# A change to a kernel

A Trainium2 kernel in raw Bass. Each change is traced through the code before it is run; then its result is given, and at the end why.

## The inputs

From the reference program:

~~~python
kernel_name = 'mk_flamingo_gated_d4_seqx_r4_de1ee5'
~~~

The reference program's inputs, by name, type and shape:

~~~text
x: float32 [8, 256, 256]
ctx_1024: float32 [8, 256, 256]
mask_Bx1xSxS2_ik1: int32 [8, 1, 256, 256]
g_xattn: float32 [4]
g_ffn: float32 [4]
L0_ffn_routing_token: float32 [256]
L0_ffn_light_gamma: float32 [256]
L0_ffn_light_w1: float32 [256, 128]
L0_ffn_light_b1: float32 [128]
L0_ffn_light_w2: float32 [128, 256]
L0_ffn_light_b2: float32 [256]
L0_ffn_heavy_gamma: float32 [256]
L0_ffn_heavy_w1: float32 [256, 1024]
L0_ffn_heavy_b1: float32 [1024]
L0_ffn_heavy_w2: float32 [1024, 256]
L0_ffn_heavy_b2: float32 [256]
L1_xattn_Wq: float32 [256, 256]
L1_xattn_bq: float32 [256]
L1_xattn_Wk: float32 [256, 256]
L1_xattn_bk: float32 [256]
L1_xattn_Wv: float32 [256, 256]
L1_xattn_bv: float32 [256]
L1_xattn_Wo: float32 [256, 256]
L1_xattn_bo: float32 [256]
L1_ffn_Wr: float32 [256, 8]
L1_ffn_W1: float32 [8, 256, 1024]
L1_ffn_b1: float32 [8, 1024]
L1_ffn_W2: float32 [8, 1024, 256]
L1_ffn_b2: float32 [8, 256]
L2_xattn_W_q: float32 [256, 256]
L2_xattn_W_k: float32 [256, 256]
L2_xattn_W_v: float32 [256, 256]
L2_xattn_W_o: float32 [256, 256]
L2_xattn_b_o: float32 [256]
L2_ffn_norm_weight: float32 [256]
L2_ffn_gate_w: float32 [8, 256]
L2_ffn_w1: float32 [8, 512, 256]
L2_ffn_b1: float32 [8, 512]
L2_ffn_w2: float32 [8, 256, 512]
L2_ffn_b2: float32 [8, 256]
L3_xattn_Wq: float32 [256, 256]
L3_xattn_bq: float32 [256]
L3_xattn_Wkv: float32 [256, 512]
L3_xattn_bkv: float32 [512]
L3_xattn_Wo: float32 [256, 256]
L3_xattn_bo: float32 [256]
L3_ffn_w1: float32 [1024, 256]
L3_ffn_conv_w: float32 [1024, 1, 3]
L3_ffn_conv_b: float32 [1024]
L3_ffn_w2: float32 [256, 1024]
~~~

## The kernel

This version passes the check below. Parts that the changes do not touch are left out, as marked.

~~~python
from contextlib import ExitStack
import numpy as np
import concourse.bass as bass
from concourse import mybir
F32 = mybir.dt.float32
F32R = mybir.dt.float32r
BF16 = mybir.dt.bfloat16
I32 = mybir.dt.int32
U32 = mybir.dt.uint32
ALU = mybir.AluOpType
ACT = mybir.ActivationFunctionType
AX = mybir.AxisListType
ds = bass.ds
P = 128
B, S, D = 8, 256, 256
HEADS, DH = 16, 16
T = B * S
TILES = T // P
KC = D // P
GROUPS = T // 512
PAIRS = HEADS // 2
STEPS = B * PAIRS
QUADS = STEPS // 2
LAYERS = 4
EXPERTS = 8
SCALE = 1.0 / DH ** 0.5
LN_EPS = 1e-5
RMS_EPS = 1e-6
STACK = 3 * DH + 1
MAXROW = 3 * DH
SLOTS = 3
KEY, TIMES_V, BACK = 4, 5, 6
PROJ_IN = {1: 48, 2: 80, 3: 128}
MASKED = -2.0 ** 100
MAGIC = 1.5 * 2.0 ** 23
NJ = {0: 9, 1: 8, 2: 4}
NT = 2 * T // P + EXPERTS - 1
RING = 4096
W0 = KC * 9 * P + 9 * D
FED = {0: T // P, 1: 2 * T // P, 2: 2 * T // P, 3: T // P}
AHEAD = 8
CUTS = 4
SPLITS = 2 * CUTS + EXPERTS - 2
ROUTE = 14
RMS = (1, 5)
BY_GROUP = (0, 4, 6)
RMS_AT = 10
OUT = {0: B, 1: B, 2: B, 3: B}
Q3P = 9
H3 = 1024
NJ3 = H3 // P
CONV_PE, CONV_DVE = (0, 2, 3, 4, 5), (1, 6, 7)
SILU = (0, 2, 1, 3, 4, 5, 6, 7)
COLS = {}
def _columns():
    at = 0
    for name, n in [("gate", 8), ("bq1", 2), ("bk1", 2), ("bq3", 2), ("bk3", 2), ("gamma_l", 2), ("gamma_h", 2),
                    ("b1_0", 9), ("norm_w", 2), ("conv_w", 24), ("conv_b", 8),
                    ("low", 1), ("low16", 1), ("expert16", 1), ("part", 1)]:
        COLS[name] = (at, n)
        at += n
    return at
NCOL = _columns()
def build(nc, io, upto=8):
    ctx = ExitStack()
    with ctx:
        def sb(name, shape, dt=F32, stack=ctx):
            return stack.enter_context(nc.sbuf_tensor(name, shape, dt))
        def sem(name, n=None):
            if n is None:
                return ctx.enter_context(nc.semaphore(name))
            return [ctx.enter_context(nc.semaphore(f"{name}{i}")) for i in range(n)]
        x_res = sb("x_res", [P, TILES, D])
        wide = sb("wide", [P, KC * T])
        xnT = wide[:].rearrange("p (c t) -> p c t", c=KC)
        onat = wide[:].rearrange("p (t d) -> p t d", t=TILES)
        xng = sb("xng", [P, 2, 4, D])
        wslot = sb("wslot", [P, 2, 4096])
        wslots = wslot[:].rearrange("p s n -> p (s n)")
        wproj = sb("wproj", [P, 4, KC, D])
        ident = sb("ident", [P, P])
        bar = sb("bar", [P, P], BF16)
        ones = sb("ones", [P, P])
        ones_r = sb("ones_r", [2, P], F32R)
        nm = sb("nm", [P, 2, P])
        cols = sb("cols", [P, NCOL])
        tg = sb("tg", [P, 8])
        st6 = sb("st6", [P, TILES, 6])
        mv = sb("mv", [P, TILES, 2])
        sml = sb("sml", [P, 12, TILES])
        s1 = sb("s1", [P, TILES])
        bvb = sb("bvb", [P, D])
        bo_f = sb("bo_f", [2, D])
        bo_s = sb("bo_s", [2, D], F32R)
        wg = sb("wg", [P, KC, EXPERTS])
        gt = sb("gt", [P, 16, TILES])
        eq = sb("eq", [P, 2, TILES, 8])
        picked = sb("picked", [P, TILES, 8])
        scan = sb("scan", [P, 2, TILES, 8])
        escan = sb("escan", [P, 4, 8])
        posf = sb("posf", [P, 2, TILES])
        pos = sb("pos", [P, 2, TILES], U32)
        tile_e = sb("tile_e", [P, 3, NT])
        table = sb("table", [1, 2, NT], I32)
        upto_e = sb("upto_e", [1, 8], I32)
        is_e = sb("is_e", [P, NT], F32R)
        iotas = sb("iotas", [P, P])
        tri = sb("tri", [P, P])
        zero = sb("zero", [P, 1])
        yo = sb("yo", [P, 2, D])
        q3 = sb("q3", [P, 8])
        def col(name, i=0, parts=P):
            return cols[0:parts, COLS[name][0] + i:COLS[name][0] + i + 1]
        at = ExitStack()
        stack = sb("stack", [P, SLOTS, 2, PAIRS, S], F32R, at)
        k_parts = sb("k_parts", [P, 2, 2, KC, 512], F32R, at)
        q_parts = sb("q_parts", [P, 2, 2, KC, 512], F32R, at)
        vpad = sb("vpad", [P, TILES, HEADS * (DH + 1) + 16], F32, at)
        mt = sb("mt", [8, 4, P], F32R, at)
        probs = sb("probs", [P, 4, 512], F32, at)
        pvs = sb("pvs", [P, 2, 256], F32, at)
        rc = sb("rc", [P, 2, 2, 4], F32, at)
        def k_hi(g):
            return k_parts[:, g % 2, 0]
        def k_lo(g):
            return k_parts[:, g % 2, 1]
        def q_lo(g):
            return q_parts[:, g % 2, 0]
        def q_hi(g):
            return q_parts[:, g % 2, 1]
        def v_heads(t, n):
            return vpad[:, t:t + n, 0:HEADS * (DH + 1)].rearrange("p t (h d) -> p t h d", d=DH + 1)
        oTs = probs
        at.close()
        ft = ExitStack()
        xn2f = sb("xn2f", [P, 2, 4, D], F32, ft)
        f0 = ExitStack()
        w0h = sb("w0h", [P, W0], F32R, f0)
        w0l = sb("w0l", [P, W0], F32R, f0)
        x0h = sb("x0h", [P, KC, T], F32R, f0)
        x0l = sb("x0l", [P, KC, T], F32R, f0)
        h0f = sb("h0f", [P, 2, 512], F32, f0)
        h0h = sb("h0h", [P, 3, 512], F32R, f0)
        h0l = sb("h0l", [P, 3, 512], F32R, f0)
        b2f = sb("b2f", [2, 2, D], F32, f0)
        b2h = sb("b2h", [2, 2, D], F32R, f0)
        b2s = sb("b2s", [2, 2, D], F32R, f0)
        f0.close()
        f3 = ExitStack()
        nT = sb("nT", [P, KC, T], BF16, f3)
        bcast = sb("bcast", [P, GROUPS, 512], F32, f3)
        hid = sb("hid", [P, 2, NJ3, 512], F32, f3)
        act3 = sb("act3", [P, 2, NJ3, 512], F32, f3)
        n2 = sb("n2", [P, NJ3, 512], BF16, f3)
        q3g = sb("q3g", [P, 2, 4, 4], F32, f3)
        amx = sb("amx", [P, 512], F32, f3)
        f3.close()
        ft.close()
        fs = ExitStack()
        whi = sb("whi", [P, 2, RING], F32R, fs)
        wlo = sb("wlo", [P, 2, RING], F32R, fs)
        xn2 = sb("xn2", [P, 2, 4, D], F32, fs)
        rs = ExitStack()
        lgT = sb("lgT", [8, 512], F32, rs)
        rs.close()
        of_e = sb("of_e", [P, 4, P], F32R, fs)
        xg = sb("xg", [P, 2, D], F32, fs)
        xh = sb("xh", [P, 2, KC, P], F32R, fs)
        xl = sb("xl", [P, 2, KC, P], F32R, fs)
        hn = sb("hn", [P, 8 * P], F32, fs)
        hh = sb("hh", [P, 8, P], F32R, fs)
        hl = sb("hl", [P, 8, P], F32R, fs)
        b1f = sb("b1f", [P, 8 * P], F32, fs)
        b1s = sb("b1s", [P, 8 * P], F32R, fs)
        b2g = sb("b2g", [P, D], F32, fs)
        b2t = sb("b2t", [P, D], F32R, fs)
        tile_of = sb("tile_of", [P, 2, TILES], F32, fs)
        row_of = sb("row_of", [P, 2, TILES], F32, fs)
        ids = sb("ids", [P, 2 * TILES, 2 * AHEAD], BF16, fs)
        idx = sb("idx", [P, AHEAD], U32, fs)
        fs.close()
        in_row = wide[:, 2048:4096].bitcast(BF16).rearrange("p (j n) -> p j n", n=P)
        def tile_in(i, p):
            if isinstance(i, int) and 2 <= i < AHEAD:
                return wide[:, T - (AHEAD - i) * D:T - (AHEAD - i - 1) * D]
            return xg[:, p]
        bh = hn[:].bitcast(F32R)
        lgs, mx8, ix8 = (hn[:, r * P:(r + 1) * P].bitcast(F32 if r < 2 else U32).rearrange("p (t e) -> p t e", e=8)
                         for r in range(3))
        w1q = wslot[:, 0, 2048:2048 + KC * H3 // 2].bitcast(BF16).rearrange("p (c h) -> p c h", c=KC)
        w2q = wslot[:, 1, 2048:2048 + NJ3 * D // 2].bitcast(BF16).rearrange("p (j d) -> p j d", d=D)
        diag = lambda j, tap: wslot[:, (3 * j + tap) // 8, 3072 + (3 * j + tap) % 8 * P:3072 + ((3 * j + tap) % 8 + 1) * P]
        yg = wslots.rearrange("p (r d) -> p r d", d=D)
        stage_i = wproj[:].rearrange("p w c n -> p (w c n)").bitcast(I32).rearrange("p (b m n) -> p b m n", b=2, m=2)
        mask_b = wslots[:, 4096:8192].bitcast(BF16).rearrange("p (b m n) -> p b m n", b=B, m=2)
        v_in = wslots[:, 0:4096].rearrange("p (t d) -> p t d", d=D)
        probs2 = xng[:].rearrange("p a t d -> p (a t d)").rearrange("p (n q) -> p n q", q=512)
        def probs_at(t, h):
            return probs[:, 2 * (t % 2) + h, :] if t % 4 < 2 else probs2[:, 2 * (t % 2) + h, :]
# ... lines 200 to 204 left out
        parts = nc.dram_tensor("qk_parts", (2, 2, 2 * DH, PAIRS, T), F32, kind="Internal").ap()
        PS = ctx.enter_context(nc.psum_tensor("PS", [P, 8, 512], F32))
# ... lines 207 to 219 left out
        k_out, q_out = sem("k_out", 2), sem("q_out", 2)
        stack_in = sem("stack_in", SLOTS)
        mt_done, row_in = sem("mt_done"), sem("row_in", 4)
        nat_mm, max_done = sem("nat_mm"), sem("max_done")
        maxT_mm = sem("maxT_mm")
        sc_mm, exp_done = sem("sc_mm"), sem("exp_done")
        pv_mm, pv_done = sem("pv_mm"), sem("pv_done")
        oT_mm, rc_done, o_done = sem("oT_mm"), sem("rc_done"), sem("o_done")
        mask_in, mask_done = sem("mask_in", 2), sem("mask_done")
# ... lines 229 to 263 left out
        def stored(out, l, g):
            n = GROUPS * l + g
            return out[n % 2], 32 * (n // 2 + 1)
# ... lines 267 to 276 left out
        def _(sp):
# ... lines 278 to 287 left out
            def store_k(l, g):
                sp.wait_ge(khi_done, GROUPS * l + g + 1)
                sp.wait_ge(klo_done, GROUPS * l + g + 1)
                for r, part in enumerate((k_hi(g), k_lo(g))):
                    sp.dma_start(rows_of(1, r, g), part.bitcast(F32)).then_inc(k_out[g % 2], 16)
# ... lines 293 to 297 left out
            def load_proj(l):
                sp.wait_ge(xo_done[l - 1], B)
# ... lines 300 to 304 left out
            for l in lo_l:
# ... lines 306 to 344 left out
                if l == 0:
                    for b in range(2, B):
                        sp.wait_ge(mask_done, b - 1)
                        load_mask(b)
                if l == 0:
                    sp.wait_ge(v_done, GROUPS)
                    sp.dma_start(wslots[:, 0:KC * NJ[0] * P].rearrange("p (c h) -> p c h", c=KC),
                                 io["W1_0"].rearrange("(c p) h -> p c h", p=P)).then_inc(w0_in, 16)
                    sp.wait_ge(sc_mm, 2 * PAIRS)
                    sp.dma_start(wslots[:, KC * NJ[0] * P:W0].rearrange("p (j d) -> p j d", d=D),
                                 io["W2_0"].rearrange("(j p) d -> p j d", p=P)).then_inc(w0_in, 16)
                    sp.wait_ge(padded, 2)
                    sp.dma_start(xs.rearrange("(i p) d -> p i d", p=P), yo[:, 0:1, :].broadcast_to([P, NT, D])
                                 ).then_inc(xs_zeroed, 16)
                if not ffn(l):
                    continue
                if l == 0:
                    sp.wait_ge(xo_done[0], B)
                    sp.dma_start(b2f[:], io["b2_0"]).then_inc(bias_in, 16)
                    for g in range(GROUPS):
                        load_ctx(g)
                    load_proj(1)
                if l in (1, 2):
                    sp.wait_ge(xo_done[l], B)
                    sp.dma_start(b1f[:, 0:NJ[l] * P], io[f"b1_{l}"]).then_inc(bias_in, 16)
                    sp.dma_start(b2g[:], io[f"b2_{l}"]).then_inc(bias_in, 16)
                    for g in range(GROUPS):
                        sp.wait_ge(xn_ready, GROUPS * (2 * l + 1) + g + 1)
                        sp.dma_start(xt[g * 512:(g + 1) * 512, :].rearrange("(t p) d -> p t d", p=P), xn_slot(2 * l + 1, g)
                                     ).then_inc(xt_out, 16)
                    n0 = NT * (l - 1)
                    def load_tile(i, p):
                        sp.wait_ge(xg_mm, n0 + i - AHEAD + 1 if isinstance(i, int) and i < AHEAD + 2 else n0 + i - 1)
                        sp.dma_start(xg[:, p], xs[ds(P * i, P), :]).then_inc(xg_in[p], 16)
                    def store_tile(i, p):
                        sp.wait_ge(yo_done, n0 + i + 1)
                        sp.dma_start(ys[ds(P * i, P), :], yo[:, p]).then_inc(ys_out[p], 16)
                    for i in range(AHEAD - 3):
                        store_tile(i, i % 2)
                    sp.wait_ge(scattered, 16 * FED[l] * l)
                    for i in range(AHEAD, AHEAD + 2):
                        load_tile(i, i % 2)
                        store_tile(i - 3, (i - 3) % 2)
                    sp.wait_ge(xg_mm, n0 + AHEAD)
                    for g in range(GROUPS):
                        i = AHEAD + 2 + g
                        load_tile(i, i % 2)
                        load_ctx(g)
                        store_tile(i - 3, (i - 3) % 2)
                    with sp.Fori(0, (NT - AHEAD - 3 - GROUPS) // 2) as k:
                        for q in range(2):
                            load_tile(2 * k + q + AHEAD + 2 + GROUPS, q)
                            store_tile(2 * k + q + AHEAD - 1 + GROUPS, (q + 1) % 2)
                    load_tile(NT - 1, 0)
                    load_proj(l + 1)
                    for i in range(NT - 4, NT):
                        store_tile(i, i % 2)
            if upto == 8:
                for g in range(GROUPS):
                    sp.wait_ge(y_done[3], 4 * (g + 1))
                    sp.dma_start(io["out"].rearrange("(t p) d -> p t d", p=P)[:, 4 * g:4 * g + 4, :],
                                 x_res[:, 4 * g:4 * g + 4, :]).then_inc(out_done, 16)
                sp.wait_ge(out_done, 16 * GROUPS)
            else:
                if upto % 2:
                    sp.wait_ge(xo_done[upto // 2], OUT[upto // 2])
                else:
                    sp.wait_ge(*ln_ready(upto // 2, upto))
                sp.dma_start(io["out"].rearrange("(t p) d -> p t d", p=P), x_res[:]).then_inc(out_done, 16)
                sp.wait_ge(out_done, 16)
        @block.gpsimd
        def _(pool):
            nc.gpsimd.memset(zero[:], 0.0).then_inc(padded, 1)
            nc.gpsimd.memset(yo[:], 0.0).then_inc(padded, 1)
            def pad_v():
                nc.gpsimd.memset(v_heads(0, TILES)[:, :, :, DH:DH + 1], 1.0).then_inc(padded, 1)
                nc.gpsimd.memset(vpad[:, :, HEADS * (DH + 1):], 0.0).then_inc(padded, 1)
            pad_v()
            def load_expert(l, e):
                slot, h = e % 2, NJ[l] * P
                nc.gpsimd.dma_start(wslot[:, slot, 0:KC * h].rearrange("p (c h) -> p c h", c=KC),
                                    io[f"W1_{l}"][e * D:(e + 1) * D, :].rearrange("(c p) h -> p c h", p=P)
                                    ).then_inc(w_in[slot], 16)
                nc.gpsimd.dma_start(wslot[:, slot, KC * h:2 * KC * h].rearrange("p (j d) -> p j d", d=D),
                                    io[f"W2_{l}"][e * h:(e + 1) * h, :].rearrange("(j p) d -> p j d", p=P)
                                    ).then_inc(w_in[slot], 16)
            def load_stack(l, b, at):
                of, h = (1, 0)[at // 2], at % 2
                if at == 0 and b >= SLOTS:
                    pool.wait_ge(sc_mm, 2 * STEPS * l + 2 * PAIRS * (b - SLOTS + 1))
                if at == 0 and b < SLOTS:
                    nc.gpsimd.dma_start(stack[MAXROW:MAXROW + 65:64, b % SLOTS, 1].rearrange("p c n -> p (c n)"),
                                        io["ones_rows"]).then_inc(stack_in[b % SLOTS], 16)
                pool.wait_ge(*stored((q_out, k_out)[of], l, b // 2))
                rows = lambda r, n: stack[64 * h + DH * r:64 * h + DH * (r + n), b % SLOTS, of]
                part = parts[of, h][:, :, b * S:(b + 1) * S]
                first, both = (0, 1) if of else (2, 0)
                nc.gpsimd.dma_start(rows(first, 1), part[0:DH]).then_inc(stack_in[b % SLOTS], 16)
                nc.gpsimd.dma_start(rows(both, 2), part).then_inc(stack_in[b % SLOTS], 16)
            def put_rows(l, n):
                j, c, b = QUADS * l + n, 2 * n % PAIRS, 2 * n // PAIRS
                pool.wait_ge(mt_done, j + 1)
                nc.gpsimd.dma_start(stack[MAXROW:MAXROW + 65:64, b % SLOTS, 0, c:c + 2, :].rearrange("p c n -> p (c n)"),
                                    mt[:, j % 4, :]).then_inc(row_in[j % 4], 16)
            for l in lo_l:
                if l:
                    pool.wait_ge(*fed(l - 1))
                    pad_v()
                if l in (1, 2) and ffn(l):
                    if l == 1:
                        pool.wait_ge(y_mm[0], GROUPS * NJ[0])
                        pool.wait_ge(sc_mm, 2 * STEPS)
                    else:
                        pool.wait_ge(y_done[1], FED[1])
                    for e in range(2):
                        load_expert(l, e)
                if l == 0:
                    def make_mask(b):
                        pool.wait_ge(mask_in[b % 2], 32 * (b // 2 + 1))
                        nc.gpsimd.tensor_scalar(mask_b[:, b], stage_i[:, b % 2], 0.0, None, ALU.is_equal
                                                ).then_inc(mask_done, 1)
                    for g in range(GROUPS):
                        pool.wait_ge(khi_done, g + 1)
                        if g >= 2:
                            pool.wait_ge(*stored(k_out, 0, g - 2))
                        nc.gpsimd.tensor_tensor(k_lo(g), ctx_at(g), k_hi(g).bitcast(F32), ALU.subtract
                                                ).then_inc(klo_done, 1)
                        if g < 2:
                            make_mask(g)
                    for at in range(4):
                        load_stack(0, 0, at)
                    pool.wait_ge(v0_in, 16)
                    for g in range(GROUPS):
                        nc.gpsimd.tensor_copy(v_heads(4 * g, 4)[:, :, :, 0:DH],
                                              v_in[:, 4 * g:4 * g + 4, :].rearrange("p t (h d) -> p t h d", d=DH)
                                              ).then_inc(v_done, 1)
                else:
                    for at in range(4):
                        load_stack(l, 0, at)
                load_stack(l, 1, 0)
                for n in range(QUADS):
                    if l == 0 and n % 2 == 1 and n // 2 + 2 < B:
                        make_mask(n // 2 + 2)
                    put_rows(l, n)
                    if (n + 5) // 4 < B:
                        load_stack(l, (n + 5) // 4, (n + 1) % 4)
                if l == 3 and ffn(3):
                    pool.wait_ge(o_done, QUADS * 4)
                    for j, c in enumerate(CONV_PE):
                        for tap in range(3):
                            nc.gpsimd.tensor_scalar(diag(j, tap), ident[:], col("conv_w", tap * NJ3 + c), None, ALU.mult
                                                    ).then_inc(diag_done, 1)
                if l == 0 and ffn(0):
                    pool.wait_ge(w0_in, 32)
                    w1 = wslots[:, 0:KC * NJ[0] * P].rearrange("p (c h) -> p c h", c=KC)
                    for c in range(KC):
                        nc.gpsimd.tensor_scalar(w1[:, c, 0:P], w1[:, c, 0:P], col("gamma_l", c), None, ALU.mult
                                                ).then_inc(w0_scaled, 1)
                        nc.gpsimd.tensor_scalar(w1[:, c, P:], w1[:, c, P:], col("gamma_h", c), None, ALU.mult
                                                ).then_inc(w0_scaled, 1)
                    for w in range(2):
                        pool.wait_ge(w0h_done, w + 1)
                        at = slice(w * W0 // 2, (w + 1) * W0 // 2)
                        nc.gpsimd.tensor_tensor(w0l[:, at], wslots[:, at], w0h[:, at].bitcast(F32), ALU.subtract
                                                ).then_inc(w0l_done, 1)
                if l in (1, 2) and ffn(l):
                    n = 2 * KC * NJ[l] * P
                    def split(e):
                        slot = e % 2
                        w, wh, wl = wslot[:, slot, 0:n], whi[:, slot, 0:n], wlo[:, slot, 0:n]
                        pool.wait_ge(tiles_done, pool.value_load(upto_e[0:1, e - 2:e - 1], min_val=1, max_val=2 * NT + 2))
                        pool.wait_ge(w_in[slot], 32 * (EXPERTS // 2 * (l - 1) + e // 2 + 1))
                        nc.gpsimd.tensor_tensor(wh, w, zero[:].broadcast_to([P, n]), ALU.add).then_inc(split_hi, 1)
                        pool.wait_ge(split_hi, SPLITS * (l - 1) + 2 * CUTS + e - 1)
                        nc.gpsimd.tensor_tensor(wl, w, wh.bitcast(F32), ALU.subtract).then_inc(split_done, 1)
                    def reload(e):
                        if e + 2 < EXPERTS:
                            pool.wait_ge(split_done, EXPERTS * (l - 1) + e + 1)
                            load_expert(l, e + 2)
                    pool.wait_ge(placed, l)
                    if l == 1:
                        pool.wait_ge(xs_zeroed, 16)
                    else:
                        pool.wait_ge(xg_in[0], 16 * ((NT + 1) // 2 - AHEAD // 2))
                        pool.wait_ge(xg_in[1], 16 * (NT // 2 - AHEAD // 2))
                    for t in range(TILES):
                        if t == 5:
                            pool.wait_ge(idx_done, l)
                            pool.wait_ge(xt_out, 16 * GROUPS * l)
                            for i in range(AHEAD):
                                nc.gpsimd.indirect_dma_start(tile_in(i, i % 2), None, xt,
                                                             bass.IndirectOffsetOnAxis(idx[:, i:i + 1], 0)
                                                             ).then_inc(xq_in[i if i < 2 else 1 + i // 2], 16)
                        for m in range(2):
                            nc.gpsimd.indirect_dma_start(xs, bass.IndirectOffsetOnAxis(pos[:, m, t:t + 1], 0),
                                                         xn_slot(2 * l + 1, t // 4)[:, t % 4, :], None
                                                         ).then_inc(scattered, 16)
                    pool.wait_ge(tables, l)
                    for e in range(2):
                        reload(e)
                    for e in range(2, EXPERTS):
                        split(e)
                        reload(e)
                    pool.wait_ge(split_done, EXPERTS * l)
                    pool.wait_ge(ys_out[0], 16 * ((NT + 1) // 2) * l)
                    pool.wait_ge(ys_out[1], 16 * (NT // 2) * l)
                    for k in range(FED[l]):
                        if k >= 8:
                            pool.wait_ge(y_done[l], k - 7)
                        nc.gpsimd.indirect_dma_start(yg[:, k, :], None, ys,
                                                     bass.IndirectOffsetOnAxis(pos[:, k % 2, k // 2:k // 2 + 1], 0)
                                                     ).then_inc(yg_in[k % 8], 16)
        @block.tensor
        def _(pe):
            pe.wait_ge(const_in, 32)
            def transposes(u, g):
                pe.wait_ge(xn_ready, GROUPS * u + g + 1)
                at = xT_bank(u, g)
                same = [n for n in range(g) if xT_bank(u, n) == at]
                if same:
                    pe.wait_ge(*((x0l_done, same[-1] + 1) if u == 1 else (xT_done, GROUPS * (u - 1) + same[-1] + 1)))
                for c in range(KC):
                    for t in range(4):
                        mm = pe.transpose(PS[:, at + c, t * P:(t + 1) * P],
                                          xn_slot(u, g)[:, t, c * P:(c + 1) * P], ident[:])
                mm.then_inc(xT_mm, 1)
            def keys_values(l, g):
                p = g % 2
                pe.wait_ge(ctx_in[g], 16 * (l + 1))
# ... lines 574 to 588 left out
                                       ctx_at(g)[:, kc, t * P:(t + 1) * P], wproj[:, 2, kc, :],
                                       start=(kc == 0), stop=(kc == KC - 1))
                mm.then_inc(v_mm, 1)
            def queries(l, g):
                pe.wait_ge(xT_done, GROUPS * (2 * l - 1) + g + 1)
                if l == 1 and g + 1 < GROUPS:
                    transposes(2 * l, g + 1)
                at = q_bank(l, g)
                if at == 4:
                    pe.wait_ge(v_done, GROUPS * (l + 1))
                if g:
                    same = [n for n in range(g) if q_bank(l, n) == at]
                    if same:
                        pe.wait_ge(qlo_done, GROUPS * l + same[-1] + 1)
                for oc in range(KC):
                    for kc in range(KC):
                        mm = pe.matmul(PS[:, at + oc, :], wproj[:, 0, kc, oc * P:(oc + 1) * P],
                                       xnT[:, kc, ds(g * 512, 512)], start=(kc == 0), stop=(kc == KC - 1))
                mm.then_inc(q_mm, 1)
            def project(l):
                if l == 0:
                    for g in range(GROUPS):
                        transposes(0, g)
                    pe.wait_ge(consts, 3)
                    return
                if l == 1:
                    for g in range(GROUPS):
                        if g == GROUPS - 1:
                            transposes(2, 0)
                        keys_values(l, g)
                    for g in range(GROUPS):
                        queries(l, g)
                else:
                    keys_values(l, 0)
                    keys_values(l, 1)
                    for g in range(GROUPS):
                        if g + 2 < GROUPS:
                            keys_values(l, g + 2)
                        transposes(2 * l, g)
                        queries(l, g)
            def attend(l):
                for n in range(QUADS + BACK):
                    k = n - KEY
                    for m in range(2):
                        if n < QUADS:
                            scores_nat(l, 2 * n + m)
                        if 0 <= k < QUADS:
                            scores_key(l, 2 * k + m)
                        if l == 0:
                            if n < QUADS:
                                mask_nat(2 * n + m)
                            if 0 <= k < QUADS:
                                mask_key(2 * k + m)
                        if m == 0:
                            if 1 <= n <= QUADS:
                                max_rows(l, n - 1)
                            if n >= BACK:
                                back(l, n - BACK)
                        elif 0 <= n - TIMES_V < QUADS:
                            times_v(l, n - TIMES_V)
            def scores_nat(l, t):
                s, b, c = STEPS * l + t, t // PAIRS, t % PAIRS
                if t == 0:
                    pe.wait_ge(qlo_done, GROUPS * (l + 1))
                    pe.wait_ge(klo_done, GROUPS * (l + 1))
                    if l:
                        pe.wait_ge(v_done, GROUPS * (l + 1))
                if c == 0:
                    loads = sum(x % SLOTS == b % SLOTS for x in range(B)) * l + b // SLOTS + 1
                    pe.wait_ge(stack_in[b % SLOTS], 128 * loads + 16 * (l + 1))
                if s:
                    pe.wait_ge(max_done, 2 * s - 1)
                q, kk = stack[:, b % SLOTS, 0, c], stack[:, b % SLOTS, 1, c]
                for qt in range(2):
                    for h in range(2):
                        rows = slice(64 * h, 64 * h + MAXROW)
                        mm = pe.matmul(PS[:, (2 * t + h) % 3, qt * S:(qt + 1) * S], q[rows, qt * P:(qt + 1) * P],
                                       kk[rows], start=(l > 0 or qt == 0), stop=(l > 0), skip_group_check=(l == 0))
                        if l and qt:
                            mm.then_inc(nat_mm, 1)
            def mask_nat(t):
                if t % PAIRS == 0:
                    pe.wait_ge(mask_done, t // PAIRS + 1)
                for h in range(2):
                    pe.matmul(PS[:, (2 * t + h) % 3, :], bar[:], mask_b[:, t // PAIRS, 0], start=False,
                              stop=True, skip_group_check=True).then_inc(nat_mm, 1)
            def max_rows(l, n):
                j = QUADS * l + n
                pe.wait_ge(max_done, 4 * j + 4)
                if j:
                    pe.wait_ge(mt_done, j)
                issued = QUADS * l + max(n + 1 - TIMES_V, 0)
                if issued:
                    pe.wait_ge(pv_done, issued)
                pe.transpose(PS[:, 6, S:S + P], nm[:, j % 2, :], ident[:]).then_inc(maxT_mm, 1)
            def scores_key(l, t):
                s, b, c = STEPS * l + t, t // PAIRS, t % PAIRS
                j = s // 2
                pe.wait_ge(row_in[j % 4], 16 * (j // 4 + 1))
                if s:
                    pe.wait_ge(exp_done, 2 * s - 1)
                q, kk = stack[:, b % SLOTS, 0, c], stack[:, b % SLOTS, 1, c]
                for kt in range(2):
                    for h in range(2):
                        rows = slice(64 * h, 64 * h + STACK)
                        mm = pe.matmul(PS[:, 3 + (2 * t + h) % 3, kt * S:(kt + 1) * S], kk[rows, kt * P:(kt + 1) * P],
                                       q[rows], start=(l > 0 or kt == 0), stop=(l > 0), skip_group_check=(l == 0))
                        if l and kt:
                            mm.then_inc(sc_mm, 1)
            def mask_key(t):
                for h in range(2):
                    pe.matmul(PS[:, 3 + (2 * t + h) % 3, :], bar[:], mask_b[:, t // PAIRS, 1], start=False,
                              stop=True, skip_group_check=True).then_inc(sc_mm, 1)
            def times_v(l, n):
                j, b = QUADS * l + n, 2 * n // PAIRS
                pe.wait_ge(exp_done, 4 * j + 4)
                if n == 0:
                    pe.wait_ge(v_done, GROUPS * (l + 1))
                    pe.wait_ge(padded, 2 * (l + 1) + 2)
                if j:
                    pe.wait_ge(pv_done, j)
                pe.wait_ge(mt_done, QUADS * l + min(n + TIMES_V, QUADS))
                for kt in range(2):
                    for strip in range(4):
                        t, h = 2 * n + strip // 2, strip % 2
                        head = 2 * (t % PAIRS) + h
                        mm = pe.matmul(PS[32 * strip:32 * strip + 32, 6, 0:S],
                                       vpad[:, 2 * b + kt, (DH + 1) * head:(DH + 1) * head + 32],
                                       probs_at(t, h)[:, kt * S:(kt + 1) * S],
                                       start=(kt == 0), stop=(kt == 1))
                mm.then_inc(pv_mm, 1)
            def back(l, n):
                j = QUADS * l + n
                pe.wait_ge(pv_done, j + 1)
                if j:
                    pe.wait_ge(o_done, j)
                for qt in range(2):
                    mm = pe.transpose(PS[:, 7, qt * P:(qt + 1) * P], pvs[:, j % 2, qt * P:(qt + 1) * P], ident[:])
                mm.then_inc(oT_mm, 1)
            def out_transposes(l, b):
                b0, p = B * (l - 1) + b, b % 2
                pe.wait_ge(o_done, QUADS * l + QUADS // B * (b + 1))
                if b >= 2:
                    pe.wait_ge(oTr_done, b0 - 1)
                for kc in range(KC):
                    for qt in range(2):
                        mm = pe.transpose(PS[:, p, kc * 256 + qt * P:kc * 256 + (qt + 1) * P],
                                          onat[:, 2 * b + qt, kc * P:(kc + 1) * P], ident[:])
                mm.then_inc(oTr_mm, 1)
            def out_project(l, b):
                b0, p = B * (l - 1) + b, b % 2
                if b == 0:
                    pe.wait_ge(bo_v, 2 * l)
                pe.wait_ge(oTr_done, b0 + 1)
                if b >= 2:
                    pe.wait_ge(xo_done[l], b - 1)
                for qt in range(2):
                    o = PS[:, 2 + p, qt * D:(qt + 1) * D]
                    pe.matmul(o, ones_r[:], bo_s[:], start=True, stop=False)
                    for kc in range(KC):
                        mm = pe.matmul(o, oTs[:, p, kc * 256 + qt * P:kc * 256 + (qt + 1) * P], wproj[:, 3, kc, :],
                                       start=False, stop=(kc == KC - 1))
                mm.then_inc(wo_mm, 1)
            def router(l, g):
                if g == 0:
                    pe.wait_ge(wg_in, 16 * l)
                else:
                    pe.wait_ge(lg_done, GROUPS * (l - 1) + g)
                    to_tokens(l, g - 1)
                for kc in range(KC):
                    mm = pe.matmul(PS[0:8, 7, :], wg[:, kc, :], xnT[:, kc, ds(g * 512, 512)],
                                   start=(kc == 0), stop=(kc == KC - 1))
                mm.then_inc(lg_mm, 1)
            def to_tokens(l, g):
                pe.wait_ge(lg_done, GROUPS * (l - 1) + g + 1)
                if g == 3:
                    pe.wait_ge(route_v[l], 1)
                for t in range(4):
                    mm = pe.transpose(PS[:, 4 + g % 3, 8 * t:8 * t + 8], lgT[:, t * P:(t + 1) * P], ident[0:8, 0:8])
                mm.then_inc(lgn_mm, 1)
            w0 = lambda w: (w[:, 0:KC * NJ[0] * P].rearrange("p (c h) -> p c h", c=KC),
                            w[:, KC * NJ[0] * P:].rearrange("p (j d) -> p j d", d=D))
            def hidden(n, j):
                q = NJ[0] * n + j
                if j == 0:
                    pe.wait_ge(x0l_done, n + 1)
                if q >= 4:
                    pe.wait_ge(h_done[0], q - 3)
                (wh, _), (wl, _) = w0(w0h), w0(w0l)
                at, cut = slice(n * 512, (n + 1) * 512), slice(j * P, (j + 1) * P)
                o = PS[:, 4 + q % 4, :]
                for c in range(KC):
                    pe.matmul(o, wh[:, c, cut], x0h[:, c, at], start=(c == 0), stop=False)
                    pe.matmul(o, wh[:, c, cut], x0l[:, c, at], start=False, stop=False)
                    mm = pe.matmul(o, wl[:, c, cut], x0h[:, c, at], start=False, stop=(c == KC - 1))
                mm.then_inc(h_mm[0], 1)
            def outputs(n, j):
# ... lines 786 to 795 left out
                for t in range(4):
                    o = PS[:, 2 * p + t // 2, (t % 2) * D:(t % 2 + 1) * D]
                    at = slice(t * P, (t + 1) * P)
                    pe.matmul(o, h0h[:, q % 3, at], wh[:, j, :], start=(j == 0 and t % 2 == 0), stop=False,
                              skip_group_check=True)
                    pe.matmul(o, h0h[:, q % 3, at], wl[:, j, :], start=False, stop=False, skip_group_check=True)
                    if j == 0:
                        for r in range(2):
                            pe.matmul(o, ones_r[:], b2s[:, r, :], start=False, stop=False, skip_group_check=True)
                    mm = pe.matmul(o, h0l[:, q % 3, at], wh[:, j, :], start=False, stop=(j == nj - 1), skip_group_check=True)
# ... lines 806 to 975 left out
            for l in lo_l:
# ... lines 977 to 979 left out
                if l:
                    out_transposes(l, 0)
                    for b in range(B):
                        if b + 1 < B:
# ... lines 984 to 992 left out
                if l:
                    pe.wait_ge(xo_done[l], B)
# ... lines 995 to 1014 left out
        def _(act):
# ... lines 1016 to 1026 left out
            def keys(l, g):
# ... lines 1028 to 1031 left out
                if g >= 2 or l:
                    act.wait_ge(*stored(k_out, l, g - 2))
# ... lines 1034 to 1037 left out
            def features(l, g):
                at = ds(g * 512, 512)
                act.wait_ge(xT_mm, GROUPS * 2 * l + g + 1)
                if l == 0 and g >= 2:
                    act.wait_ge(*stored(q_out, l, g - 2))
# ... lines 1043 to 1045 left out
            def queries(l, g):
                act.wait_ge(q_mm, GROUPS * (l - 1) + g + 1)
                act.wait_ge(*stored(q_out, l, g - 2))
# ... lines 1049 to 1081 left out
            def exps(l, t):
                s = STEPS * l + t
                j = s // 2
                for h in range(2):
                    act.wait_ge(sc_mm, 2 * s + h + 1)
# ... lines 1087 to 1102 left out
            def attend(l):
                for n in range(QUADS + TIMES_V):
                    k = n - KEY
# ... lines 1106 to 1111 left out
                    if n >= TIMES_V:
                        take_pv(l, n - TIMES_V)
            def take_oT(l, b):
                b0 = B * (l - 1) + b
# ... lines 1116 to 1119 left out
            def split_high(l, e, q):
                n, slot = 2 * KC * NJ[l] * P // CUTS, e % 2
                at = slice(q * n, (q + 1) * n)
# ... lines 1123 to 1192 left out
            def quantised():
# ... lines 1194 to 1207 left out
                def integers(g):
                    for h in range(2):
# ... lines 1210 to 1212 left out
                        at = slice(h * 256, (h + 1) * 256)
# ... lines 1214 to 1226 left out
            for l in lo_l:
                project(l)
                attend(l)
                if l:
                    for b in range(B):
# ... lines 1232 to 1237 left out
                if l == 0:
# ... lines 1239 to 1241 left out
                    for w in range(2):
                        at = slice(w * W0 // 2, (w + 1) * W0 // 2)
# ... lines 1244 to 1267 left out
        def _(dve):
# ... lines 1269 to 1385 left out
            def keys_values(l, g):
                dve.wait_ge(khi_done, GROUPS * l + g + 1)
                dve.wait_ge(*stored(k_out, l, g - 2))
# ... lines 1389 to 1403 left out
            def queries(l, g):
                dve.wait_ge(qhi_done, GROUPS * l + g + 1)
                if l or g >= 2:
                    dve.wait_ge(*stored(q_out, l, g - 2))
# ... lines 1408 to 1416 left out
            def project(l):
                if l == 0:
                    for g in range(GROUPS + 2):
# ... lines 1420 to 1428 left out
                        if g == GROUPS + 1:
                            dve.wait_ge(const_in, 32)
                            nc.vector.tensor_scalar(bar[:], ident[:], MASKED, None, ALU.mult).then_inc(consts, 1)
# ... lines 1432 to 1446 left out
            def maximum(l, t, h):
                s = STEPS * l + t
                j = s // 2
                dve.wait_ge(nat_mm, 2 * s + h + 1)
# ... lines 1451 to 1461 left out
            def divide(l, n):
                j, b = QUADS * l + n, 2 * n // PAIRS
                dve.wait_ge(rc_done, j + 1)
                at = 64 * (2 * n % PAIRS // 2)
# ... lines 1466 to 1468 left out
            def attend(l):
                for n in range(QUADS + BACK):
# ... lines 1471 to 1473 left out
                    if n >= BACK:
                        reciprocals(l, n - BACK)
                    if n < QUADS:
                        maximum(l, 2 * n + 1, 0)
                    if n >= BACK:
                        divide(l, n - BACK)
                    if n < QUADS:
                        maximum(l, 2 * n + 1, 1)
                    if l == 0:
                        b = (n - BACK) // 4 - 1
                        if b >= 0 and (n - BACK) % 4 == 0:
                            add_out0(b)
                        if b >= 0 and (n - BACK) % 4 == 1:
                            stats_out0(b)
            def add_out(l, more):
                for b in range(B):
                    dve.wait_ge(wo_mm, B * (l - 1) + b + 1)
# ... lines 1491 to 1501 left out
                dve.wait_ge(xo_done[l], B)
                for t in range(2):
                    stats(2 * l + 1, 2 * B - 2 + t)
            def split_low(l, e, q):
                n = 2 * KC * NJ[l] * P // CUTS
                at = slice(q * n, (q + 1) * n)
# ... lines 1508 to 1545 left out
            def add_out0(b):
                dve.wait_ge(o_done, QUADS // B * b + QUADS // B)
# ... lines 1548 to 1575 left out
            def plan(l):
# ... lines 1577 to 1631 left out
                for m in range(2):
                    at = slice(m * TILES, (m + 1) * TILES)
# ... lines 1634 to 1669 left out
            def sparse(l):
# ... lines 1671 to 1685 left out
                def d(i):
                    for h in range(nh):
                        dve.wait_ge(hh_done, h0 + nh * i + h + 1)
                        at = slice(4 * h, 4 * h + 4)
# ... lines 1690 to 1774 left out
            def quantised():
# ... lines 1776 to 1820 left out
                for g in range(GROUPS):
# ... lines 1822 to 1835 left out
                    for h in range(2):
                        at = slice(h * 256, (h + 1) * 256)
                        nc.vector.tensor_tensor(a[:, :, at], a[:, :, at], PS[:, 3, at].unsqueeze(1).broadcast_to([P, NJ3, 256]),
                                                ALU.mult).then_inc(q3_p, 1)
                    for h in range(2):
                        at = slice(h * 256, (h + 1) * 256)
# ... lines 1842 to 1850 left out
            for l in lo_l:
# ... lines 1852 to 1857 left out
                if l == 0:
                    add_out0(B - 1)
                    stats_out0(B - 1)
# ... lines 1861 to 1868 left out
                elif l == 0:
                    split_b2()
                    layernorm(l, u, 0)
                    for g in range(GROUPS):
# ... lines 1873 to 1875 left out
                        at = slice(g * 512, (g + 1) * 512)
# ... lines 1877 to 1891 left out
def constants():
    return {"ones_rows": np.ones((2, PAIRS * S), np.float32), "ident": np.eye(P, dtype=np.float32),
            "tri": np.triu(np.ones((P, P), np.float32), 1),
            "iotas": np.ascontiguousarray(np.broadcast_to(np.arange(P, dtype=np.float32), (P, P)))}
def layout(a):
    c = np.ascontiguousarray
    columns = lambda v: v.reshape(-1, P).T
# ... lines 1899 to 1901 left out
    by_row = np.arange(D).reshape(PAIRS, 2, DH).transpose(1, 2, 0).ravel()
    heads = lambda v: columns(v[by_row])
    proj = lambda wq, wk, wv, wo: c(np.stack([wq[:, by_row], wk[by_row][:, by_row], wv[by_row], wo]))
# ... lines 1905 to 1913 left out
        np.arange(P, dtype=np.float32).reshape(P, 1),
    ]
    ctx = a["ctx_1024"].reshape(T, D)
    mask = a["mask_Bx1xSxS2_ik1"].reshape(B, S, S)
    out = constants()
    out.update({
# ... lines 1920 to 1930 left out
        "b2_0": rows(np.stack([a["L0_ffn_light_b2"], a["L0_ffn_heavy_b2"]]), 2),
# ... lines 1932 to 1940 left out
def kernel(**inputs):
# ... lines 1942 to 1950 left out
    return got.results[0]["out_dram"].reshape(B, S, D)
~~~

## The check

Each version is built for the chip and then run in the instruction-level simulator with its race detector on. The run must end, and the outputs must be finite and agree with the reference within bounds. A version can fail by a data race, a semaphore race, a deadlock, NaN or inf, wrong values, a read of memory that it has not written, or a refusal by the build. The simulator fills memory that was never written with NaN and refuses most reads of bytes that still belong to an earlier tile.

## Change 1, to the kernel above

~~~diff
--- before.py
+++ after.py
@@ -669,9 +669,13 @@
             def mask_nat(t):
                 if t % PAIRS == 0:
                     pe.wait_ge(mask_done, t // PAIRS + 1)
-                for h in range(2):
-                    pe.matmul(PS[:, (2 * t + h) % 3, :], bar[:], mask_b[:, t // PAIRS, 0], start=False,
-                              stop=True, skip_group_check=True).then_inc(nat_mm, 1)
+                for a in range(2):
+                    for h in range(2):
+                        at = slice(64 * (h ^ a), 64 * (h ^ a) + 64)
+                        mm = pe.matmul(PS[:, (2 * t + h) % 3, :], bar[at], mask_b[at, t // PAIRS, 0], start=False,
+                                       stop=(a == 1), skip_group_check=True)
+                        if a:
+                            mm.then_inc(nat_mm, 1)
             def max_rows(l, n):
                 j = QUADS * l + n
                 pe.wait_ge(max_done, 4 * j + 4)
@@ -696,9 +700,13 @@
                         if l and kt:
                             mm.then_inc(sc_mm, 1)
             def mask_key(t):
-                for h in range(2):
-                    pe.matmul(PS[:, 3 + (2 * t + h) % 3, :], bar[:], mask_b[:, t // PAIRS, 1], start=False,
-                              stop=True, skip_group_check=True).then_inc(sc_mm, 1)
+                for a in range(2):
+                    for h in range(2):
+                        at = slice(64 * (h ^ a), 64 * (h ^ a) + 64)
+                        mm = pe.matmul(PS[:, 3 + (2 * t + h) % 3, :], bar[at], mask_b[at, t // PAIRS, 1], start=False,
+                                       stop=(a == 1), skip_group_check=True)
+                        if a:
+                            mm.then_inc(sc_mm, 1)
             def times_v(l, n):
                 j, b = QUADS * l + n, 2 * n // PAIRS
                 pe.wait_ge(exp_done, 4 * j + 4)
~~~

### Trace

1. The hunks, in order.
 - Hunk 1, `mask_nat(t)`: one K=128 matmul per `h` becomes two K=64 matmuls. Loop `a` is outside and `h` inside, with `at = slice(64 * (h ^ a), ...)`. It touches `bar`, `mask_b[..., 0]`, PSUM banks `(2 * t + h) % 3`, and `nat_mm`, which is now raised only for `a == 1`.
 - Hunk 2, `mask_key(t)`: the same split over `mask_b[..., 1]`, banks `3 + (2 * t + h) % 3`, and `sc_mm`.

2. Operands and shapes. `bar` is [128, 128] bf16, so `bar[at]` is [64, 128], giving K=64 and M=128. `mask_b` takes 4096 fp32 words, or 8192 bf16 elements, over b=8 and m=2, so n=512. `mask_b[at, t // PAIRS, 0]` is [64, 512]. The output `PS[:, bank, :]` is [128, 512] fp32, exactly one bank. Both inputs start at partition 0 or both at 64, which are legal row-tile starts. The operands are legal for TensorE.

3. Values. `bar` is `ident * MASKED`, diagonal with -2^100. Rows 0-63 supply output partitions 0-63 and zeros elsewhere; rows 64-127 supply the other half. For `h=0` the halves come as 0 then 64; for `h=1`, as 64 then 0. Both halves reach each bank once, and the extra terms are zeros. If both writes land, the sum is the former sum. Neither matmul uses `start=True`, so no written bits are cleared. `scores_nat` at l=0 starts only at `qt == 0`, and its second half finds clear bits and overwrites; both column halves are then set before the mask. The values close.

4. Semaphore counts. Formerly `nat_mm` rose once for h=0 and once for h=1 per t. Now `if a: mm.then_inc(nat_mm, 1)` also gives two increments, h=0 first. At t=0 the waits `nat_mm >= 2 * s + h + 1` are 1 and 2; at t=31 they are 63 and 64; at t=63 they are 127 and 128. All are reached. `sc_mm` likewise reaches 2, 64 and 128, and `load_stack` waits on `sc_mm` at multiples of 16. The totals are unchanged, so no deadlock arises from a count.

5. Inputs are written before they are read. `pe.wait_ge(mask_done, t // PAIRS + 1)` still precedes the first mask matmul of each batch. `mask_key` runs `KEY`=4 quads later than `mask_nat`, after that wait for the same batch. `bar` is covered by `pe.wait_ge(consts, 3)` in `project(0)`. Slicing rows reads only bytes already guarded.

6. Row tiles and banks before the change, at t=0, l=0. `scores_nat` issues h=0 on rows 0-47 (`64 * h` to `64 * h + MAXROW`) into bank 0, and h=1 on rows 64-111 into bank 1, for qt=0 and then qt=1. Within one t each bank is written by only one 64-row tile. The old mask matmul used all 128 rows, so it could share the array with neither tile.

7. The new sequence at t=0:
 - a=0, h=0: rows 0-63, bank 0.
 - a=0, h=1: rows 64-127, bank 1.
 - a=1, h=0: rows 64-127, bank 0, `nat_mm` +1.
 - a=1, h=1: rows 0-63, bank 1, `nat_mm` +1.
 Bank 0 is written by row tile 0 and then by row tile 64; bank 1 by 64 and then by 0. Is there a wait between the two writers of one bank? The printed loop holds no `wait_ge` between them, and the a=0 matmuls raise nothing that could be waited on.

8. Does queue order suffice? The Trainium skill's PSUM page states that different row tiles cannot access the same PSUM bank at the same time and that software must ensure the synchronization. It also reports a measured `PSUM_COLLISION` for two TensorE writes from different row tiles of one tiling mode into one bank and quadrant. Here M=128, so all four quadrants are shared, and both tiles are 64 rows high, in one mode. The width is 512 columns.

9. A test against timing. The TensorE page says that matmuls start and complete in program order. The a=1, h=0 matmul also uses the same rows as a=0, h=1, which was issued before it and starts after a=0, h=0. With equal N=512 this makes a real overlap on bank 0 narrow or absent: the row-0 stream should end slightly before row tile 64 is free again. The same holds for bank 1. So a collision on silicon is not certain. Yet this staggering rests on stream durations, not on a semaphore, and the PSUM page puts synchronization of two row tiles on software. The suspicion therefore stands for a checker that demands an ordering.

10. A middle trip, t=31: banks 62 % 3 = 2 and 63 % 3 = 0, each again crossed by both tiles. The last, t=63: banks 126 % 3 = 0 and 127 % 3 = 1. The pattern repeats on every trip. `mask_key` does the same in banks 3-5: at t=0, bank 3 gets rows 0-63 then 64-127, and bank 4 the reverse.

11. Neighbours. For 4 <= n < `QUADS`, `scores_key` lies between `scores_nat` and `mask_nat`, in banks 3-5. The a=0 mask matmul uses the same row tile as the scores of its bank: h=0 at rows 0, h=1 at rows 64. Only a=1 crosses. The following `scores_nat(t+1)` puts h=1 (rows 64) into bank `(2t+3) % 3`, the old h=0 bank. It first waits for `max_done >= 2 * s - 1`, which for s=t+1 is 2t+1, the read of that bank. That reuse is guarded through `nat_mm` and `max_done`.

12. Readers. `maximum` waits for the increment on the a=1 matmul, but its bank also holds the a=0 write from the other row tile. In-order matmul completion covers that on silicon. A checker that treats row tiles as separately ordered would find this unordered as well. It is secondary to the write pair.

13. Weighing. Values, counts, shapes and input readiness hold. The fault met first is at the first `mask_nat(0)`: two matmuls from row tiles 0 and 64 write bank 0 with no semaphore between them. The forecast is a PSUM bank race reported by the race detector. The remaining doubt is whether queue order between two matmuls is accepted as ordering across row tiles; if it is, the version would pass.

Verdict before the run: it fails with a data race (chance of passing: 30 in 100).

### Result

The version failed with a data race.

~~~text
PsumBankConflict: PSUM bank conflict (core 0): PE WRITE(PS) and the earlier PE WRITE(PS) both use PSUM bank 0, partitions 0-31, and nothing orders them: the earlier instruction is PE instruction #37 and engine PE is only synchronized with PE instructions through #32. PSUM collision: two Tensor Engine matmuls from different row tiles (stationary operands at SBUF partitions 0 and 64, tiling mode 64x128) write the same PSUM bank quadrant (partitions 0-127 and 0-127) without ordering. The PE array runs different row tiles of one tiling mode concurrently; on trn2 this is NRT error 1004 (PSUM_COLLISION) at 4 or more fp32 columns per matmul and silently wrong sums at 1-2 columns.
Prior Instruction I-1984 :  PE Matmult wait:S[mask_done]>=1 out=[dt.float32@PS_set:[[4096, 128], [1, 512]]] in=[dt.bfloat16@wslot_set+8192:[[16384, 64], [1, 512]], dt.bfloat16@bar_set:[[128, 64], [1, 128]]] start_tensor_calc=False stop_tensor_calc=False tile_size=(64, 128) tile_position=(0, 0) 
Current Instruction I-1986 :  PE Matmult out=[dt.float32@PS_set:[[4096, 128], [1, 512]]] in=[dt.bfloat16@wslot_set+1056768:[[16384, 64], [1, 512]], dt.bfloat16@bar_set+8192:[[128, 64], [1, 128]]] start_tensor_calc=False stop_tensor_calc=True tile_size=(64, 128) tile_position=(64, 0)  update:S[nat_mm]++1
~~~

## Trying a fix

Steps 7 and 8 found it: PE #37 (I-1984, tile 0, a=0, h=0) and I-1986 (tile 64, a=1, h=0) write bank 0, but PE is synchronized only through #32. A completion wait must separate the passes in `mask_nat` and `mask_key`; the split and both counts stay.

~~~diff
--- before.py
+++ after.py
@@ -227,4 +227,5 @@
         oT_mm, rc_done, o_done = sem("oT_mm"), sem("rc_done"), sem("o_done")
         mask_in, mask_done = sem("mask_in", 2), sem("mask_done")
+        nat_half_mm, key_half_mm = sem("nat_half_mm"), sem("key_half_mm")
         oTr_mm, oTr_done = sem("oTr_mm"), sem("oTr_done")
         wo_mm, xo_done = sem("wo_mm"), sem("xo_done", LAYERS)
@@ -671,4 +672,6 @@
                     pe.wait_ge(mask_done, t // PAIRS + 1)
                 for a in range(2):
+                    if a:
+                        pe.wait_ge(nat_half_mm, t + 1)
                     for h in range(2):
                         at = slice(64 * (h ^ a), 64 * (h ^ a) + 64)
@@ -677,4 +680,6 @@
                         if a:
                             mm.then_inc(nat_mm, 1)
+                    if a == 0:
+                        mm.then_inc(nat_half_mm, 1)
             def max_rows(l, n):
                 j = QUADS * l + n
@@ -702,4 +707,6 @@
             def mask_key(t):
                 for a in range(2):
+                    if a:
+                        pe.wait_ge(key_half_mm, t + 1)
                     for h in range(2):
                         at = slice(64 * (h ^ a), 64 * (h ^ a) + 64)
@@ -708,4 +715,6 @@
                         if a:
                             mm.then_inc(sc_mm, 1)
+                    if a == 0:
+                        mm.then_inc(key_half_mm, 1)
             def times_v(l, n):
                 j, b = QUADS * l + n, 2 * n // PAIRS
~~~

Each a=0 pass raises its own semaphore once, on its last matmul, and the a=1 pass waits for `t + 1`. In-order matmul completion makes that cover both banks and the earlier scores. Counts reach 64, and the next increment follows the wait, so neither a deadlock nor a semaphore race should arise. The risks are two more semaphores beside left-out declarations and a hidden later bank conflict; a pass is likely. Chance of passing: 85 in 100.

The patched version passed the check.

The run confirms that a completion wait between the passes, in both functions, satisfies the check; the patched version was not run on a chip. The patch cures the fault. The K=64 split and the pairing of two row tiles within each pass stay; overlap across the two passes is given up. The second pass waits for both first-pass matmuls at once, slightly more order than each bank needs. Neither function's wait was tested alone.

## Why change 1 failed

The deciding rule stands in the Trainium skill's PSUM page: different row tiles may not access one PSUM bank at the same time, and software must order them. Before the change, each bank got its mask from one K=128 matmul on `bar[:]`, spanning all rows, so no second 64-row tile wrote it between the scores and the read.

The hazard is real on trn2: the page measured error 1004 for such writes at 4 or more columns. Whether this exact staggered issue order overlaps on a chip was not run. The in-order start and completion on the TensorE page does not replace the ordering that the PSUM page leaves to software.

The trace in hindsight. Steps 7 and 8 decided it and hold. Step 9 rested on stream durations when it called the overlap "narrow or absent"; that stays unmeasured. The result settles the doubt left in step 13: the check does not accept queue order between matmuls of different row tiles of one mode as ordering. Step 10's same pattern in `mask_key`, banks 3-5, follows from the code, but the failing run stopped earlier; the patched version has a wait there too. Step 12's concern about the reader was not reported in either run. In the patched version the increment that `maximum` waits for comes after PE's own wait for the a=0 pass.

To carry over. When a full-height matmul is split along K into row tiles, list which row tile writes each PSUM bank and quadrant. Where two different tiles of one tiling mode write the same one, look for a wait on the earlier write's completion between them and do not rely on TensorE program order alone. The increment may stand on a later matmul, as in the patch, because matmuls complete in order.
